# First LayerNorm statistics in the attention phase: Vector engine loop over the resident input, with the GpSimd staging copies and their semaphores removed

A Trainium2 kernel in raw Bass, reviewed for correctness before it was run.

## The reference

~~~python
import numpy as np
import jax
import jax.numpy as jnp
def _softmax(x, axis=-1):
    return jax.nn.softmax(x, axis=axis)
def _gelu(x):
    return jax.nn.gelu(x, approximate=True)
def _silu(x):
    return jax.nn.silu(x)
def _sigmoid(x):
    return jax.nn.sigmoid(x)
def _layernorm(x, axis=-1, eps=1e-05):
    m = jnp.mean(x, axis=axis, keepdims=True)
    v = jnp.var(x, axis=axis, keepdims=True)
    return (x - m) / jnp.sqrt(v + eps)
def _scatter_add(tgt, idx, src, axis=0):
    return tgt.at[idx].add(src)
def _segment_sum(src, seg, n):
    return jax.ops.segment_sum(src, seg, n)
kernel_name = 'mk_seq_preln_d1_jaxref_r8_9f6566'
def setup_inputs(seed: int=0):
    np.random.seed(seed)
    _w = jnp.asarray
    def _L0_attn_setup():
        import jax, jax.numpy as jnp
        import numpy as np
        DIM = 128
        HEADS = 16
        HEAD_DIM = DIM // HEADS
        B, S = (4, 512)
        key = jax.random.key(seed)
        ks = jax.random.split(key, 8)
        sc = 1.0 / np.sqrt(DIM)
        return {'x': jax.random.normal(ks[0], (B, S, DIM), dtype=jnp.float32), 'Wq': jax.random.normal(ks[1], (DIM, DIM), dtype=jnp.float32) * sc, 'Wk': jax.random.normal(ks[2], (DIM, DIM), dtype=jnp.float32) * sc, 'Wv': jax.random.normal(ks[3], (DIM, DIM), dtype=jnp.float32) * sc, 'Wp': jax.random.normal(ks[4], (DIM, DIM), dtype=jnp.float32) * sc, 'bp': jnp.zeros((DIM,), dtype=jnp.float32), 'conv_w': jax.random.normal(ks[5], (DIM, 3), dtype=jnp.float32) * (1.0 / np.sqrt(3.0)), 'conv_b': jnp.zeros((DIM,), dtype=jnp.float32)}
    _L0_attn_in = _L0_attn_setup()
    def _L0_ffn_setup():
        import jax, jax.numpy as jnp
        import numpy as np
        B, L, D = (1, 256, 128)
        E, H, G, K = (64, 32, 64, 16)
        def _grouped_routing_scores(router_scores):
            T, En = router_scores.shape
            Tq = T // G
            budget = Tq * K
            order = jnp.argsort(-router_scores, axis=0)
            sorted_vals = jnp.take_along_axis(router_scores, order, axis=0)
            group_score = sorted_vals.reshape(Tq, G, En).sum(axis=1)
            _, top_flat = jax.lax.top_k(group_score.reshape(-1), budget)
            gmask = jnp.zeros((Tq * En,), bool).at[top_flat].set(True).reshape(Tq, En)
            mask_sorted = jnp.broadcast_to(gmask[:, None, :], (Tq, G, En)).reshape(T, En)
            mask = jnp.zeros((T, En), bool).at[order, jnp.arange(En)[None, :]].set(mask_sorted)
            fs = jnp.where(mask, router_scores, 0.0)
            return fs / (fs.sum(axis=-1, keepdims=True) + 1e-06)
        key = jax.random.key(seed)
        ks = jax.random.split(key, 6)
        s = lambda k, shape, scale: jax.random.normal(k, shape, jnp.float32) * scale
        return {'x': jax.random.normal(ks[0], (B, L, D), jnp.float32), 'Wr': s(ks[1], (D, E), D ** (-0.5)), 'br': jnp.zeros((E,), jnp.float32), 'Wup': s(ks[2], (E, D, H), D ** (-0.5)), 'bup': jnp.zeros((E, H), jnp.float32), 'Wgate': s(ks[3], (E, D, H), D ** (-0.5)), 'bgate': jnp.zeros((E, H), jnp.float32), 'Wdown': s(ks[4], (E, H, D), H ** (-0.5)), 'bdown': jnp.zeros((E, D), jnp.float32)}
    _L0_ffn_in = _L0_ffn_setup()
    _d = {'L0_attn_x': _L0_attn_in['x'], 'L0_attn_Wq': _L0_attn_in['Wq'], 'L0_attn_Wk': _L0_attn_in['Wk'], 'L0_attn_Wv': _L0_attn_in['Wv'], 'L0_attn_Wp': _L0_attn_in['Wp'], 'L0_attn_bp': _L0_attn_in['bp'], 'L0_attn_conv_w': _L0_attn_in['conv_w'], 'L0_attn_conv_b': _L0_attn_in['conv_b'], 'L0_ffn_Wr': _L0_ffn_in['Wr'], 'L0_ffn_br': _L0_ffn_in['br'], 'L0_ffn_Wup': _L0_ffn_in['Wup'], 'L0_ffn_bup': _L0_ffn_in['bup'], 'L0_ffn_Wgate': _L0_ffn_in['Wgate'], 'L0_ffn_bgate': _L0_ffn_in['bgate'], 'L0_ffn_Wdown': _L0_ffn_in['Wdown'], 'L0_ffn_bdown': _L0_ffn_in['bdown']}
    _x0 = _d['L0_attn_x']
    _d['L0_attn_x'] = jax.random.normal(jax.random.fold_in(jax.random.key(seed), 1), (16, 512, 128), dtype=_x0.dtype)
    del _x0
    return _d
def reference(L0_attn_x, L0_attn_Wq, L0_attn_Wk, L0_attn_Wv, L0_attn_Wp, L0_attn_bp, L0_attn_conv_w, L0_attn_conv_b, L0_ffn_Wr, L0_ffn_br, L0_ffn_Wup, L0_ffn_bup, L0_ffn_Wgate, L0_ffn_bgate, L0_ffn_Wdown, L0_ffn_bdown):
    def _L0_attn_ref(x, Wq, Wk, Wv, Wp, bp, conv_w, conv_b):
        import jax, jax.numpy as jnp
        import numpy as np
        DIM = 128
        HEADS = 16
        HEAD_DIM = DIM // HEADS
        B, S = (4, 512)
        b, s, d = x.shape
        def split_heads(t):
            return t.reshape(b, s, HEADS, HEAD_DIM).transpose(0, 2, 1, 3)
        q = split_heads(x @ Wq.T)
        k = split_heads(x @ Wk.T)
        v = split_heads(x @ Wv.T)
        q = jax.nn.elu(q) + 1.0
        k = jax.nn.elu(k) + 1.0
        kv_state = jnp.einsum('bhnd,bhne->bhde', k, v)
        k_state = k.sum(axis=2)
        attn_out = jnp.einsum('bhnd,bhde->bhne', q, kv_state)
        denom = jnp.maximum(jnp.einsum('bhnd,bhd->bhn', q, k_state), 1e-06)[..., None]
        attn_out = (attn_out / denom).transpose(0, 2, 1, 3).reshape(b, s, d)
        xp = jnp.pad(x, ((0, 0), (1, 1), (0, 0)))
        local = xp[:, :-2, :] * conv_w[:, 0] + xp[:, 1:-1, :] * conv_w[:, 1] + xp[:, 2:, :] * conv_w[:, 2] + conv_b
        return (attn_out + local) @ Wp.T + bp
    def _L0_ffn_ref(x, Wr, br, Wup, bup, Wgate, bgate, Wdown, bdown):
        import jax, jax.numpy as jnp
        import numpy as np
        B, L, D = (1, 256, 128)
        E, H, G, K = (64, 32, 64, 16)
        def _grouped_routing_scores(router_scores):
            T, En = router_scores.shape
            Tq = T // G
            budget = Tq * K
            order = jnp.argsort(-router_scores, axis=0)
            sorted_vals = jnp.take_along_axis(router_scores, order, axis=0)
            group_score = sorted_vals.reshape(Tq, G, En).sum(axis=1)
            _, top_flat = jax.lax.top_k(group_score.reshape(-1), budget)
            gmask = jnp.zeros((Tq * En,), bool).at[top_flat].set(True).reshape(Tq, En)
            mask_sorted = jnp.broadcast_to(gmask[:, None, :], (Tq, G, En)).reshape(T, En)
            mask = jnp.zeros((T, En), bool).at[order, jnp.arange(En)[None, :]].set(mask_sorted)
            fs = jnp.where(mask, router_scores, 0.0)
            return fs / (fs.sum(axis=-1, keepdims=True) + 1e-06)
        Bx, Lx, Dx = x.shape
        xt = x.reshape(-1, Dx)
        router_scores = jax.nn.softmax(xt @ Wr + br, axis=-1)
        fs = _grouped_routing_scores(router_scores)
        up = jnp.einsum('td,edh->teh', xt, Wup) + bup
        gate = jnp.einsum('td,edh->teh', xt, Wgate) + bgate
        h = jax.nn.silu(up) * gate * fs[:, :, None]
        out = jnp.einsum('teh,ehd->td', h, Wdown) + fs @ bdown
        return out.reshape(Bx, Lx, Dx)
    x = L0_attn_x
    x = x + _L0_attn_ref(_layernorm(x, axis=-1), L0_attn_Wq, L0_attn_Wk, L0_attn_Wv, L0_attn_Wp, L0_attn_bp, L0_attn_conv_w, L0_attn_conv_b)
    x = x + _L0_ffn_ref(_layernorm(x, axis=-1), L0_ffn_Wr, L0_ffn_br, L0_ffn_Wup, L0_ffn_bup, L0_ffn_Wgate, L0_ffn_bgate, L0_ffn_Wdown, L0_ffn_bdown)
    return x
_drawn_inputs = setup_inputs
def setup_inputs(seed=0):
    import zlib
    import numpy as np
    out = dict(_drawn_inputs(seed))
    spreads = {'L0_attn_bp': (0.0, 0.1),
     'L0_attn_conv_b': (0.0, 0.1),
     'L0_ffn_br': (0.0, 0.368),
     'L0_ffn_bup': (0.0, 0.652),
     'L0_ffn_bgate': (0.0, 0.659),
     'L0_ffn_bdown': (0.0, 0.395)}
    factors = {'L0_attn_Wq': 5.029, 'L0_attn_Wk': 2.685}
    for name, (base, spread) in spreads.items():
        noise = np.random.default_rng([zlib.crc32(name.encode()), seed]).standard_normal(out[name].shape)
        drawn = base * np.exp(spread * noise) if base else spread * noise
        out[name] = jnp.asarray(drawn.astype(out[name].dtype))
    for name, factor in factors.items():
        out[name] = (out[name] * factor).astype(out[name].dtype)
    return out
~~~

## The kernel before

This version passed the check below.

Parts that the change does not touch are left out, as marked.

~~~python
from contextlib import ExitStack
import concourse.bass as bass
from concourse import mybir
F32 = mybir.dt.float32
F32R = mybir.dt.float32r
I32 = mybir.dt.int32
ALU = mybir.AluOpType
ACT = mybir.ActivationFunctionType
AX_X = mybir.AxisListType.X
P = 128
BATCH, SEQ = 16, 512
TOK = BATCH * SEQ
TT = SEQ // P
NT = TOK // P
HEADS, HD = 16, 8
E, H = 64, 32
CH = E * H // P
EPC = P // H
GROUP, KEEP = 64, 16
NG = TOK // GROUP
BUDGET = NG * KEEP
HALF = TOK // 2
HB = BATCH // 2
LN_EPS = 1e-5
DEN_EPS = 1e-6
SAMPLE = HALF // 4
LEVELS = (1.0 / E, 1.25 / E)
LEVEL_ROUNDS = 4
SPREAD = 0.025
SLACK = 40.0
ROUNDS = 1
CHUNK = 32
FOUND = HALF // CHUNK * 8
RUN = 256
WG = 2 * RUN // GROUP
ROUND = float(1 << 23)
ABOVE = 1e6
C_ID, C_BLOCK, C_ONES, C_PAIR, C_IOTA, C_TRI, C_HEAD, C_SEL = 0, 128, 256, 384, 512, 640, 704, 720
C_END = C_SEL + CH * P
V_CONV, V_CONVB, V_BUP, V_BGATE = 0, 3, 4, 4 + CH
V_END = 4 + 2 * CH
ONE = 1
def start_semaphores(nc, sems, zeros=()):
    with nc.Block() as block:
        @block.vector
        def _(dve):
            for s in zeros:
                dve.sem_clear(s)
        @block.sync
        def _(sp):
            for s in sems[0::3]:
                sp.sem_clear(s)
                sp.sem_inc(s, ONE)
        @block.scalar
        def _(act):
            for s in sems[1::3]:
                act.sem_clear(s)
                act.sem_inc(s, ONE)
        @block.tensor
        def _(pe):
            for s in sems[2::3]:
                pe.sem_clear(s)
                pe.sem_inc(s, ONE)
def fold_statistics(dve, st, tmp, mean, chain):
    dve.tensor_tensor(tmp[:, 0, :], st[:, :, 1], st[:, :, 4], ALU.add).then_inc(chain, 1)
    dve.tensor_tensor(tmp[:, 1, :], st[:, :, 1], st[:, :, 4], ALU.subtract).then_inc(chain, 1)
    dve.tensor_tensor(tmp[:, 2, :], st[:, :, 2], st[:, :, 5], ALU.add).then_inc(chain, 1)
    dve.wait_ge(chain, ONE + 3)
    dve.tensor_scalar(mean[:, :], tmp[:, 0, :], 0.5, None, ALU.mult).then_inc(chain, 1)
    dve.tensor_tensor(tmp[:, 3, :], tmp[:, 1, :], tmp[:, 1, :], ALU.mult).then_inc(chain, 1)
    dve.wait_ge(chain, ONE + 5)
    dve.scalar_tensor_tensor(tmp[:, 4, :], tmp[:, 3, :], P / 4.0, tmp[:, 2, :], ALU.mult, ALU.add).then_inc(chain, 1)
def run_slots(eng, slot):
    n = BATCH // 2
    slot((0, 0), None, None)
    slot((0, 1), (0, 0), None)
    with eng.Fori(0, n - 1) as i:
        slot((i + 1, 0), (i, 1), (i, 0))
        slot((i + 1, 1), (i + 1, 0), (i, 1))
    slot(None, (n - 1, 1), (n - 1, 0))
    slot(None, None, (n - 1, 1))
def attention_phase(nc, x, wqT, wkvT, wpT, bp, cst, par, xres, st):
    sems = []
    with ExitStack() as ctx:
        def sb(name, shape, dt=F32):
            return ctx.enter_context(nc.sbuf_tensor(name, shape, dt))
        def sb2(name, shape, dt=F32):
            return [sb(f"{name}{u}", shape, dt) for u in range(2)]
        def ps2(name, shape):
            return [ctx.enter_context(nc.psum_tensor(f"{name}{u}", shape, F32)) for u in range(2)]
        def sem(name):
            sems.append(ctx.enter_context(nc.semaphore(name)))
            return sems[-1]
        def sem2(name):
            return [sem(f"{name}{u}") for u in range(2)]
        wq_sb = sb("wq_sb", [P, P])
        wkv_sb = sb("wkv_sb", [P, 2 * P])
        wp_sb = sb("wp_sb", [P, P])
        bp_sb = sb("bp_sb", [1, SEQ])
        rstd = sb("rstd", [P, NT])
        std = sb("std", [P, NT])
        tmp = sb("tmp", [P, 5, NT])
        mean = sb("mean", [P, NT])
        x2s = sb2("x2s", [P, TT, P])
        bst = sb2("bst", [P, TT, 6])
        stat = sb2("stat", [P, 2, TT])
        xn = sb2("xn", [P, TT, P])
        xnT = sb2("xnT", [P, SEQ + 2])
        eq = sb2("eq", [P, SEQ])
        rq = sb2("rq", [P, SEQ])
        ek = sb2("ek", [P, TT, P])
        rk = sb2("rk", [P, TT, P])
        qT = sb2("qT", [P, SEQ])
        kk = sb2("kk", [P, TT, P])
        v1 = sb2("v1", [P, TT, P + 1])
        loc0 = sb2("loc0", [P, SEQ])
        loc1 = sb2("loc1", [P, SEQ])
        loc2 = sb2("loc2", [P, SEQ])
        kvs = sb2("kvs", [P, P + HEADS])
        den = sb2("den", [P, TT, HEADS])
        rden = sb2("rden", [P, TT, HEADS])
        att = sb2("att", [P, TT, P])
        yT = sb2("yT", [P, SEQ])
        psT = ps2("psT", [P, SEQ])
        psQ = ps2("psQ", [P, SEQ])
        psKV = ps2("psKV", [P, TT, 2 * P])
        x_in = [sem(f"x_in{k}") for k in range(4)]
        w_in = sem("w_in")
        staged = sem2("staged")
        bn1_done = sem2("bn1_done")
        st1_done = sem2("st1_done")
        st2_done = sem2("st2_done")
        var_done = sem("var_done")
        x2_kept = sem2("x2_kept")
        std_done = sem("std_done")
        rstd_done = sem("rstd_done")
        pads_done = sem("pads_done")
        stat_done = sem2("stat_done")
        xn_ready = sem2("xn_ready")
        xT_ps = sem2("xT_ps")
        xnT_ready = sem2("xnT_ready")
        q_ps = sem2("q_ps")
        kv_ps = sem2("kv_ps")
        q_act = sem2("q_act")
        kv_act = sem2("kv_act")
        loc0_ready = sem2("loc0_ready")
        loc1_ready = sem2("loc1_ready")
        loc2_ready = sem2("loc2_ready")
        q_ready = sem2("q_ready")
        k_ready = sem2("k_ready")
        kvs_ps = sem2("kvs_ps")
        kvs_ready = sem2("kvs_ready")
        at_ps = sem2("at_ps")
        den_done = sem2("den_done")
        rden_done = sem2("rden_done")
        at_ready = sem2("at_ready")
        aT_ps = sem2("aT_ps")
        y_ready = sem2("y_ready")
        o_ps = sem2("o_ps")
        x2_ready = sem2("x2_ready")
        bn2_done = sem2("bn2_done")
        NX = 4
        start_semaphores(nc, sems)
        block = ctx.enter_context(nc.Block())
        @block.sync
        def _(sp):
            xt = x.rearrange("b (j p) d -> p (b j) d", p=P)
            for k in range(NX):
                n = NT // NX
                sp.dma_start(xres[:, k * n:(k + 1) * n, :], xt[:, k * n:(k + 1) * n, :]).then_inc(x_in[k], 16)
        @block.gpsimd
        def _(pool):
            for u in range(2):
                pool.memset(xnT[u][:, 0:1], 0.0).then_inc(pads_done, 1)
                pool.memset(xnT[u][:, SEQ + 1:SEQ + 2], 0.0).then_inc(pads_done, 1)
                pool.memset(v1[u][:, :, P:P + 1], 1.0).then_inc(pads_done, 1)
            for k in range(NX):
                pool.wait_ge(x_in[k], ONE + 16)
                with pool.Fori(k * BATCH // NX // 2, (k + 1) * BATCH // NX // 2) as i:
                    for u in range(2):
                        pool.wait_ge(bn1_done[u], ONE + TT * i)
                        pool.tensor_copy(x2s[u][:, :, :], xres[:, bass.ds((2 * i + u) * TT, TT), :]).then_inc(staged[u], 1)
            with pool.Fori(0, BATCH // 2) as i:
                for u in range(2):
                    pool.wait_ge(x2_ready[u], ONE + i + 1)
                    pool.tensor_copy(xres[:, bass.ds((2 * i + u) * TT, TT), :], x2s[u][:, :, :]).then_inc(x2_kept[u], 1)
        @block.scalar
        def _(act):
            for dst, src in ((wq_sb[:, :], wqT), (wkv_sb[:, :], wkvT), (wp_sb[:, :], wpT), (bp_sb[:, :], bp)):
                act.dma_start(dst, src).then_inc(w_in, 16)
            act.wait_ge(var_done, ONE + 6)
            act.activation(std[:, :], tmp[:, 4, :], ACT.Sqrt, bias=par[:, V_END:V_END + 1],
                           scale=1.0 / P).then_inc(std_done, 1)
            act.wait_ge(pads_done, ONE + 6)
            def slot(ahead, front, back):
                if front:
                    i, u = front
                    act.wait_ge(xT_ps[u], ONE + i + 1)
                    act.wait_ge(loc2_ready[u], ONE + i)
                    act.activation(xnT[u][:, 1:SEQ + 1], psT[u][:, :], ACT.Copy).then_inc(xnT_ready[u], 1)
                    act.wait_ge(q_ps[u], ONE + i + 1)
                    act.wait_ge(q_ready[u], ONE + i)
                    act.activation(eq[u][:, :], psQ[u][:, :], ACT.Exp).then_inc(q_act[u], 1)
                    act.activation(rq[u][:, :], psQ[u][:, :], ACT.Relu).then_inc(q_act[u], 1)
                    act.wait_ge(kv_ps[u], ONE + i + 1)
                    act.wait_ge(k_ready[u], ONE + i)
                    act.activation(ek[u][:, :, :], psKV[u][:, :, 0:P], ACT.Exp).then_inc(kv_act[u], 1)
                    act.activation(rk[u][:, :, :], psKV[u][:, :, 0:P], ACT.Relu).then_inc(kv_act[u], 1)
                    act.wait_ge(kvs_ps[u], ONE + i)
                    act.activation(v1[u][:, :, 0:P], psKV[u][:, :, P:2 * P], ACT.Copy).then_inc(kv_act[u], 1)
                    act.wait_ge(xnT_ready[u], ONE + i + 1)
                    act.wait_ge(loc1_ready[u], ONE + i)
                    act.activation(loc0[u][:, :], xnT[u][:, 1:SEQ + 1], ACT.Identity,
                                   bias=par[:, V_CONVB:V_CONVB + 1],
                                   scale=par[:, V_CONV + 1:V_CONV + 2]).then_inc(loc0_ready[u], 1)
            run_slots(act, slot)
        @block.tensor
        def _(pe):
            pe.wait_ge(w_in, ONE + 64)
            def turn_rows(i, u):
                pe.wait_ge(xn_ready[u], ONE + TT * i + TT)
                pe.wait_ge(y_ready[u], ONE + i)
                for j in range(TT):
                    mm = pe.transpose(psT[u][:, j * P:(j + 1) * P], xn[u][:, j, :], cst[:, C_ID:C_ID + P])
                mm.then_inc(xT_ps[u], 1)
            def query(i, u):
                pe.wait_ge(xnT_ready[u], ONE + i + 1)
                pe.wait_ge(x2_ready[u], ONE + i)
                pe.matmul(psQ[u][:, :], wq_sb[:, :], xnT[u][:, 1:SEQ + 1],
                          start=True, stop=True).then_inc(q_ps[u], 1)
            def key_value(i, u):
                pe.wait_ge(at_ready[u], ONE + i)
                for j in range(TT):
                    mm = pe.matmul(psKV[u][:, j, :], xnT[u][:, 1 + j * P:1 + (j + 1) * P], wkv_sb[:, :],
                                   start=True, stop=True)
                mm.then_inc(kv_ps[u], 1)
            def states(i, u):
                pe.wait_ge(k_ready[u], ONE + i + 1)
                pe.wait_ge(kv_act[u], ONE + 3 * i + 3)
                for j in range(TT):
                    mm = pe.matmul(psKV[u][:, 0, 0:P + 1], kk[u][:, j, :], v1[u][:, j, :],
                                   start=(j == 0), stop=(j == TT - 1))
                mm.then_inc(kvs_ps[u], 1)
            def attend(i, u):
                pe.wait_ge(kvs_ready[u], ONE + 2 * i + 2)
                pe.wait_ge(q_ready[u], ONE + i + 1)
                for j in range(TT):
                    mm = pe.matmul(psKV[u][:, j, 0:P + HEADS], qT[u][:, j * P:(j + 1) * P], kvs[u][:, :],
                                   start=True, stop=True)
                mm.then_inc(at_ps[u], 1)
            def turn_attention(i, u):
                pe.wait_ge(at_ready[u], ONE + i + 1)
                for j in range(TT):
                    mm = pe.transpose(psT[u][:, j * P:(j + 1) * P], att[u][:, j, :], cst[:, C_ID:C_ID + P])
                mm.then_inc(aT_ps[u], 1)
            def project(i, u):
                pe.wait_ge(y_ready[u], ONE + i + 1)
                for j in range(TT):
                    mm = pe.matmul(psQ[u][:, j * P:(j + 1) * P], yT[u][:, j * P:(j + 1) * P], wp_sb[:, :],
                                   start=False, stop=(j == TT - 1))
                mm.then_inc(o_ps[u], 1)
            def slot(ahead, front, back):
                if front:
                    turn_rows(*front)
                if back:
                    states(*back)
                    i, u = back
                    pe.wait_ge(q_act[u], ONE + 2 * i + 2)
                    pe.matmul(psQ[u][:, :], cst[0:1, C_ONES:C_ONES + P], bp_sb[:, :], start=True, stop=False)
                if front:
                    query(*front)
                if back:
                    attend(*back)
                if front:
                    key_value(*front)
                if back:
                    turn_attention(*back)
                    project(*back)
            run_slots(pe, slot)
        @block.vector
        def _(dve):
            with dve.Fori(0, BATCH // 2) as i:
                for u in range(2):
                    dve.wait_ge(staged[u], ONE + i + 1)
                    dve.wait_ge(st1_done[u], ONE + i)
                    for j in range(TT):
                        dve.bn_stats(bst[u][:, j, :], x2s[u][:, j, :]).then_inc(bn1_done[u], 1)
                for u in range(2):
                    dve.wait_ge(bn1_done[u], ONE + TT * i + TT)
                    dve.tensor_scalar(st[:, bass.ds((2 * i + u) * TT, TT), :], bst[u][:, :, :], 1.0, None,
                                      ALU.mult).then_inc(st1_done[u], 1)
            for u in range(2):
                dve.wait_ge(st1_done[u], ONE + BATCH // 2)
            fold_statistics(dve, st, tmp, mean, var_done)
            dve.wait_ge(std_done, ONE + 1)
            dve.reciprocal(rstd[:, :], std[:, :]).then_inc(rstd_done, 1)
            dve.wait_ge(rstd_done, ONE + 1)
            def normalise(i, u):
                t0 = (2 * i + u) * TT
                dve.wait_ge(xn_ready[u], ONE + TT * i)
                dve.tensor_scalar(stat[u][:, 0, :], mean[:, bass.ds(t0, TT)], 1.0, None,
                                  ALU.mult).then_inc(stat_done[u], 1)
                dve.tensor_scalar(stat[u][:, 1, :], rstd[:, bass.ds(t0, TT)], 1.0, None,
                                  ALU.mult).then_inc(stat_done[u], 1)
                dve.wait_ge(stat_done[u], ONE + 2 * i + 2)
                dve.wait_ge(xT_ps[u], ONE + i)
                for j in range(TT):
                    dve.tensor_scalar(xn[u][:, j, :], xres[:, bass.ds(t0 + j, 1), :], stat[u][:, 0, j:j + 1],
                                      stat[u][:, 1, j:j + 1], ALU.subtract, ALU.mult).then_inc(xn_ready[u], 1)
            def feature_maps(i, u):
                dve.wait_ge(q_act[u], ONE + 2 * i + 2)
                dve.wait_ge(at_ps[u], ONE + i)
                dve.scalar_tensor_tensor(qT[u][:, :], eq[u][:, :], 1.0, rq[u][:, :],
                                         ALU.min, ALU.add).then_inc(q_ready[u], 1)
                dve.wait_ge(kv_act[u], ONE + 3 * i + 2)
                dve.wait_ge(kvs_ps[u], ONE + i)
                dve.scalar_tensor_tensor(kk[u][:, :, :], ek[u][:, :, :], 1.0, rk[u][:, :, :],
                                         ALU.min, ALU.add).then_inc(k_ready[u], 1)
            def first_tap(i, u):
                dve.wait_ge(loc0_ready[u], ONE + i + 1)
                dve.wait_ge(loc2_ready[u], ONE + i)
                dve.scalar_tensor_tensor(loc1[u][:, :], xnT[u][:, 0:SEQ], par[:, V_CONV:V_CONV + 1],
                                         loc0[u][:, :], ALU.mult, ALU.add).then_inc(loc1_ready[u], 1)
            def last_tap(i, u):
                dve.wait_ge(loc1_ready[u], ONE + i + 1)
                dve.wait_ge(y_ready[u], ONE + i)
                dve.scalar_tensor_tensor(loc2[u][:, :], xnT[u][:, 2:SEQ + 2], par[:, V_CONV + 2:V_CONV + 3],
                                         loc1[u][:, :], ALU.mult, ALU.add).then_inc(loc2_ready[u], 1)
            def mask_states(i, u):
                dve.wait_ge(kvs_ps[u], ONE + i + 1)
                dve.wait_ge(at_ps[u], ONE + i)
                dve.tensor_tensor(kvs[u][:, 0:P], psKV[u][:, 0, 0:P], cst[:, C_BLOCK:C_BLOCK + P],
                                  ALU.mult).then_inc(kvs_ready[u], 1)
                dve.tensor_scalar(kvs[u][:, P:P + HEADS], cst[:, C_HEAD:C_HEAD + HEADS],
                                  psKV[u][:, 0, P:P + 1], None, ALU.mult).then_inc(kvs_ready[u], 1)
            def divide(i, u):
                dve.wait_ge(at_ps[u], ONE + i + 1)
                dve.wait_ge(rden_done[u], ONE + i)
                dve.tensor_scalar(den[u][:, :, :], psKV[u][:, :, P:P + HEADS], 1e-6, None,
                                  ALU.max).then_inc(den_done[u], 1)
                dve.wait_ge(den_done[u], ONE + i + 1)
                dve.wait_ge(at_ready[u], ONE + i)
                dve.reciprocal(rden[u][:, :, :], den[u][:, :, :]).then_inc(rden_done[u], 1)
                dve.wait_ge(rden_done[u], ONE + i + 1)
                dve.wait_ge(aT_ps[u], ONE + i)
                dve.tensor_tensor(att[u][:, :, :].rearrange("p j (h e) -> p j h e", e=HD),
                                  psKV[u][:, :, 0:P].rearrange("p j (h e) -> p j h e", e=HD),
                                  rden[u][:, :, :].unsqueeze(3).broadcast_to([P, TT, HEADS, HD]),
                                  ALU.mult).then_inc(at_ready[u], 1)
            def add_local(i, u):
                dve.wait_ge(aT_ps[u], ONE + i + 1)
                dve.wait_ge(loc2_ready[u], ONE + i + 1)
                dve.wait_ge(o_ps[u], ONE + i)
                dve.tensor_tensor(yT[u][:, :], psT[u][:, :], loc2[u][:, :], ALU.add).then_inc(y_ready[u], 1)
            def add_residual(i, u):
                dve.wait_ge(o_ps[u], ONE + i + 1)
                dve.wait_ge(x2_kept[u], ONE + i)
                dve.tensor_tensor(x2s[u][:, :, :], psQ[u][:, :].rearrange("p (j d) -> p j d", d=P),
                                  xres[:, bass.ds((2 * i + u) * TT, TT), :], ALU.add).then_inc(x2_ready[u], 1)
            def statistics(i, u):
                dve.wait_ge(x2_ready[u], ONE + i + 1)
                dve.wait_ge(st2_done[u], ONE + i)
                for j in range(TT):
                    dve.bn_stats(bst[u][:, j, :], x2s[u][:, j, :]).then_inc(bn2_done[u], 1)
                dve.wait_ge(bn2_done[u], ONE + TT * i + TT)
                dve.tensor_scalar(st[:, bass.ds((2 * i + u) * TT, TT), :], bst[u][:, :, :], 1.0, None,
                                  ALU.mult).then_inc(st2_done[u], 1)
            def slot(ahead, front, back):
                if back:
                    mask_states(*back)
                    first_tap(*back)
                if ahead:
                    normalise(*ahead)
                if back:
                    divide(*back)
                    last_tap(*back)
                    add_local(*back)
                if front:
                    feature_maps(*front)
                if back:
                    add_residual(*back)
                    statistics(*back)
            run_slots(dve, slot)
def router_phase(nc, wr, br, cst, par, xres, st, xH, xL, score, xsave):
    sems = []
    with ExitStack() as ctx:
        def sb(name, shape, dt=F32):
            return ctx.enter_context(nc.sbuf_tensor(name, shape, dt))
        def sb2(name, shape, dt=F32):
            return [sb(f"{name}{u}", shape, dt) for u in range(2)]
        def ps2(name, shape):
            return [ctx.enter_context(nc.psum_tensor(f"{name}{u}", shape, F32)) for u in range(2)]
        def sem(name):
            sems.append(ctx.enter_context(nc.semaphore(name)))
            return sems[-1]
        def sem2(name):
            return [sem(f"{name}{u}") for u in range(2)]
        wr_sb = sb("wr_sb", [P, E])
        br_sb = sb("br_sb", [P, E])
        tmp = sb("r_tmp", [P, 5, NT])
        mean = sb("r_mean", [P, NT])
        std = sb("r_std", [P, NT])
        rstd = sb("r_rstd", [P, NT])
        stat = sb2("r_stat", [P, 2, TT])
        xn = sb2("r_xn", [P, TT, P])
        xT = sb2("r_xT", [P, SEQ])
        lg = sb2("r_lg", [P, TT, E])
        lc = sb2("r_lc", [P, TT, E])
        mx = sb2("r_mx", [P, TT])
        ex = sb2("r_ex", [P, TT, E])
        sm = sb2("r_sm", [P, TT])
        rs = sb2("r_rs", [P, TT])
        pr = sb2("r_pr", [P, TT, E])
        psT = ps2("r_psT", [P, SEQ])
        psR = ps2("r_psR", [P, TT, E])
        psS = ps2("r_psS", [P, TT // 2, P])
        w_in = sem("r_w_in")
        saved = sem("r_saved")
        var_done = sem("r_var_done")
        std_done = sem("r_std_done")
        rstd_done = sem("r_rstd_done")
        stat_done = sem2("r_stat_done")
        xn_ready = sem2("r_xn_ready")
        xT_ps = sem2("r_xT_ps")
        xT_ready = sem2("r_xT_ready")
        xH_ready = sem2("r_xH_ready")
        xL_ready = sem2("r_xL_ready")
        lg_ps = sem2("r_lg_ps")
        lg_done = sem2("r_lg_done")
        mx_done = sem2("r_mx_done")
        lc_done = sem2("r_lc_done")
        ex_done = sem2("r_ex_done")
        sm_done = sem2("r_sm_done")
        rs_done = sem2("r_rs_done")
        pr_done = sem2("r_pr_done")
        pT_ps = sem2("r_pT_ps")
        sc_done = sem2("r_sc_done")
        start_semaphores(nc, sems)
        block = ctx.enter_context(nc.Block())
        @block.sync
        def _(sp):
            sp.dma_start(wr_sb[:, :], wr).then_inc(w_in, 16)
            sp.dma_start(br_sb[:, :], br.partition_broadcast(P)).then_inc(w_in, 16)
            sp.dma_start(xsave, xres[:, :, :]).then_inc(saved, 16)
            sp.wait_ge(saved, ONE + 16)
        @block.scalar
        def _(act):
            act.wait_ge(var_done, ONE + 6)
            act.activation(std[:, :], tmp[:, 4, :], ACT.Sqrt, bias=par[:, V_END:V_END + 1],
                           scale=1.0 / P).then_inc(std_done, 1)
            def slot(ahead, front, back):
                if front:
                    i, u = front
                    act.wait_ge(xT_ps[u], ONE + i + 1)
                    act.wait_ge(lg_ps[u], ONE + i)
                    act.wait_ge(xL_ready[u], ONE + i)
                    act.activation(xT[u][:, :], psT[u][:, :], ACT.Copy).then_inc(xT_ready[u], 1)
                    act.activation(xH[:, bass.ds((i + u * HB) * SEQ, SEQ)], psT[u][:, :],
                                   ACT.Copy).then_inc(xH_ready[u], 1)
                if back:
                    i, u = back
                    act.wait_ge(lc_done[u], ONE + i + 1)
                    act.wait_ge(pr_done[u], ONE + i)
                    act.activation(ex[u][:, :, :], lc[u][:, :, :], ACT.Exp).then_inc(ex_done[u], 1)
                    act.wait_ge(pT_ps[u], ONE + i + 1)
                    dst = score[u * E:(u + 1) * E, bass.ds(i * SEQ, SEQ)].rearrange("e (a r t) -> e a r t", r=2, t=P)
                    for r in range(2):
                        act.activation(dst[:, :, r, :], psS[u][r * E:(r + 1) * E, :, :],
                                       ACT.Copy).then_inc(sc_done[u], 1)
            run_slots(act, slot)
        @block.gpsimd
        def _(pool):
            with pool.Fori(0, HB) as i:
                for u in range(2):
                    pool.wait_ge(xH_ready[u], ONE + i + 1)
                    at = bass.ds((i + u * HB) * SEQ, SEQ)
                    pool.tensor_tensor(xL[:, at], xT[u][:, :], xH[:, at].bitcast(F32),
                                       ALU.subtract).then_inc(xL_ready[u], 1)
        @block.tensor
        def _(pe):
            pe.wait_ge(w_in, ONE + 32)
            def slot(ahead, front, back):
                if front:
                    i, u = front
                    pe.wait_ge(xn_ready[u], ONE + TT * i + TT)
                    pe.wait_ge(xH_ready[u], ONE + i)
                    for j in range(TT):
                        mm = pe.transpose(psT[u][:, j * P:(j + 1) * P], xn[u][:, j, :], cst[:, C_ID:C_ID + P])
                    mm.then_inc(xT_ps[u], 1)
                    pe.wait_ge(xT_ready[u], ONE + i + 1)
# ... lines 491 to 505 left out
        def _(dve):
            fold_statistics(dve, st, tmp, mean, var_done)
            dve.wait_ge(std_done, ONE + 1)
            dve.reciprocal(rstd[:, :], std[:, :]).then_inc(rstd_done, 1)
            dve.wait_ge(rstd_done, ONE + 1)
            dve.wait_ge(w_in, ONE + 32)
            def normalise(i, u):
                t0 = (i + u * HB) * TT
                dve.wait_ge(xn_ready[u], ONE + TT * i)
                dve.tensor_scalar(stat[u][:, 0, :], mean[:, bass.ds(t0, TT)], 1.0, None,
                                  ALU.mult).then_inc(stat_done[u], 1)
                dve.tensor_scalar(stat[u][:, 1, :], rstd[:, bass.ds(t0, TT)], 1.0, None,
                                  ALU.mult).then_inc(stat_done[u], 1)
                dve.wait_ge(stat_done[u], ONE + 2 * i + 2)
                dve.wait_ge(xT_ps[u], ONE + i)
                for j in range(TT):
                    dve.tensor_scalar(xn[u][:, j, :], xres[:, bass.ds(t0 + j, 1), :], stat[u][:, 0, j:j + 1],
                                      stat[u][:, 1, j:j + 1], ALU.subtract, ALU.mult).then_inc(xn_ready[u], 1)
            def shift(i, u):
# ... lines 525 to 613 left out
def routing_phase(nc, wupT, wgateT, wdn, bdn, sel, cst, score, wU, wG, wD, selR, bdR, onesR, w_stage, bd_stage):
    sems = []
    with ExitStack() as ctx:
        def sb(name, shape, dt=F32):
            return ctx.enter_context(nc.sbuf_tensor(name, shape, dt))
        def sem(name):
            sems.append(ctx.enter_context(nc.semaphore(name)))
# ... lines 621 to 653 left out
        G = sb("G", [E, NG])
        M = sb("M", [E, NG])
# ... lines 656 to 678 left out
        psC = ctx.enter_context(nc.psum_tensor("psC", [E, 1], F32))
        psA = ctx.enter_context(nc.psum_tensor("psA", [E, NG], F32))
        psB = ctx.enter_context(nc.psum_tensor("psB", [E, NG], F32))
        psS = ctx.enter_context(nc.psum_tensor("psS", [P, LEVEL_ROUNDS], F32))
        psK = ctx.enter_context(nc.psum_tensor("psK", [P, 2], F32))
        psQ = ctx.enter_context(nc.psum_tensor("psQ", [P, 2], F32))
        psX = ctx.enter_context(nc.psum_tensor("psX", [1, 1], F32))
# ... lines 686 to 780 left out
        def _(dve):
# ... lines 782 to 934 left out
            useless = dve.value_load(miss_all[:, :], min_val=0, max_val=P * HALF)
            with dve.If(useless != 0):
                full = Tally()
                src, dst = score, S0
# ... lines 939 to 1009 left out
            surplus = dve.value_load(excess[:, :], min_val=0, max_val=2 * E * HALF)
            with dve.If(surplus != 0):
                dve.tensor_scalar(S0[:, :], score[:, :], thr, 0.0, ALU.is_equal, ALU.add,
                                  accum_out=same[:, :]).then_inc(tied, 1)
# ... lines 1014 to 1034 left out
def experts_phase(nc, out, xsave, par, cst, score, xH, xL, wU, wG, wD, selR, bdR, onesR):
    sems = []
    with ExitStack() as ctx:
        def sb(name, shape, dt=F32, side="left"):
            return ctx.enter_context(nc.sbuf_tensor(name, shape, dt, side=side))
        def sb2(name, shape, dt=F32):
            return [sb(f"{name}{u}", shape, dt) for u in range(2)]
        def ps2(name, shape):
            return [ctx.enter_context(nc.psum_tensor(f"{name}{u}", shape, F32)) for u in range(2)]
        def sem(name):
            sems.append(ctx.enter_context(nc.semaphore(name)))
# ... lines 1046 to 1062 left out
        psO = ctx.enter_context(nc.psum_tensor("psO", [P, SEQ], F32))
        psT = ctx.enter_context(nc.psum_tensor("psT_e", [P, SEQ], F32))
        fs_high = sem2("fs_high")
        fs_ready = sem2("fs_ready")
        raw_in = [ctx.enter_context(nc.semaphore(f"raw_in{u}")) for u in range(2)]
        xr_in = [ctx.enter_context(nc.semaphore(f"xr_in{u}")) for u in range(2)]
# ... lines 1069 to 1085 left out
        QC = 2 * CH // 4
        LAG = 4
        TURN = LAG + 1
        SUMS = TURN + 3
# ... lines 1090 to 1092 left out
        def _(sp):
            with sp.Fori(0, HB) as i:
                for h in range(2):
                    sp.wait_ge(y_ready[h], ONE + TT * i + TT)
                    sp.dma_start(out_t[bass.ds(i + h * HB, 1)].rearrange("b p j d -> (b p) j d"),
                                 xr[h][:, :, :]).then_inc(y_out[h], 16)
            for h in range(2):
                sp.wait_ge(y_out[h], ONE + 16 * HB)
        @block.gpsimd
        def _(pool):
            with pool.Fori(0, HB) as i:
                for h in range(2):
                    pool.wait_ge(y_out[h], ONE + 16 * i)
                    for part in (0, E):
                        pool.dma_start(raw[h][part:part + E, :],
                                       score[h * E:(h + 1) * E, bass.ds(i * SEQ, SEQ)]).then_inc(raw_in[h], 16)
                    pool.dma_start(xr[h][:, :, :], xsave[:, bass.ds((i + h * HB) * TT, TT), :]).then_inc(xr_in[h], 16)
                    pool.wait_ge(raw_in[h], 32 * i + 32)
                    pool.tensor_tensor(fs[h][:, :], raw[h][:, :], cst[:, C_ONES:C_ONES + 1].broadcast_to([P, SEQ]),
# ... lines 1112 to 1116 left out
        def run_pairs(eng, step):
            for g in range(2 * CH):
                step(0, g, True)
            with eng.Fori(1, HB) as i:
                for g in range(2 * CH):
                    step(i, g, False)
# ... lines 1123 to 1160 left out
        def _(pe):
            def products(i, g):
                h, c = g // CH, g % CH
                p, n = g % 2, i * CH + g // 2
                tok = bass.ds((i + h * HB) * SEQ, SEQ)
                lo, hi = c * P, (c + 1) * P
                if c == 0:
# ... lines 1168 to 1271 left out
def build(nc, a, out):
    with ExitStack() as ctx:
        def sb(name, shape, dt=F32):
            return ctx.enter_context(nc.sbuf_tensor(name, shape, dt))
        cst = sb("cst", [P, C_SEL])
        par = sb("par", [P, V_END + 1])
        st = sb("st", [P, NT, 6])
        score = sb("score", [P, HALF])
        xsave = nc.dram_tensor("xsave", [P, NT, P], F32).ap()
        tables_in = ctx.enter_context(nc.semaphore("tables_in"))
        eps_set = ctx.enter_context(nc.semaphore("eps_set"))
        with nc.Block() as block:
            @block.sync
            def _(sp):
# ... lines 1286 to 1292 left out
        with nc.sbuf_tensor("xres", [P, NT, P], F32, side="right") as xres:
            attention_phase(nc, a["x"], a["wqT"], a["wkvT"], a["wpT"], a["bp"], cst, par, xres, st)
            xH = sb("xH", [P, TOK], F32R)
            xL = sb("xL", [P, TOK], F32R)
            router_phase(nc, a["wr"], a["br"], cst, par, xres, st, xH, xL, score, xsave)
        wU = sb("wU", [P, 2, E * H], F32R)
        wG = sb("wG", [P, 2, E * H], F32R)
# ... lines 1300 to 1303 left out
        with (nc.sbuf_tensor("w_stage", [P, E * H], F32) as w_stage,
              nc.sbuf_tensor("bd_stage", [P, P], F32) as bd_stage):
# ... lines 1306 to 1308 left out
def constants():
    import numpy as np
    k, m = np.arange(P)[:, None], np.arange(P)[None, :]
    c = np.zeros((P, C_END), np.float32)
# ... lines 1313 to 1322 left out
def kernel(**inputs):
    import numpy as np
    import concourse.bacc as bacc
    from concourse.bass_utils import run_bass_kernel_spmd
    v = {k: np.asarray(x) for k, x in inputs.items()}
# ... lines 1328 to 1330 left out
    arrays = {
# ... lines 1332 to 1335 left out
        "bp": np.tile(attn("bp"), TT).reshape(1, SEQ),
# ... lines 1337 to 1348 left out
    aps = {k: nc.dram_tensor(k + "_dram", x.shape, F32, kind="ExternalInput").ap() for k, x in arrays.items()}
    out = nc.dram_tensor("out_dram", (BATCH, SEQ, P), F32, kind="ExternalOutput").ap()
# ... lines 1351 to 1354 left out
~~~

## The change

The first LayerNorm statistics are now computed directly from the resident input `xres`. Previously GpSimd copied each batch row into `x2s`, and the Vector engine ran `bn_stats` into `bst` and then copied the result into `st`. Now the Vector engine waits for each quarter of the input load and loops over its 16 tiles. Each `bn_stats` reads `xres` and writes `st` at a loop-indexed address, which removes the GpSimd copies, the Vector copies and several semaphores.

~~~diff
--- before.py
+++ after.py
@@ -125,11 +125,9 @@
         psQ = ps2("psQ", [P, SEQ])
         psKV = ps2("psKV", [P, TT, 2 * P])
         x_in = [sem(f"x_in{k}") for k in range(4)]
         w_in = sem("w_in")
-        staged = sem2("staged")
-        bn1_done = sem2("bn1_done")
-        st1_done = sem2("st1_done")
+        bn1_done = sem("bn1_done")
         st2_done = sem2("st2_done")
         var_done = sem("var_done")
         x2_kept = sem2("x2_kept")
         std_done = sem("std_done")
@@ -173,14 +171,8 @@
             for u in range(2):
                 pool.memset(xnT[u][:, 0:1], 0.0).then_inc(pads_done, 1)
                 pool.memset(xnT[u][:, SEQ + 1:SEQ + 2], 0.0).then_inc(pads_done, 1)
                 pool.memset(v1[u][:, :, P:P + 1], 1.0).then_inc(pads_done, 1)
-            for k in range(NX):
-                pool.wait_ge(x_in[k], ONE + 16)
-                with pool.Fori(k * BATCH // NX // 2, (k + 1) * BATCH // NX // 2) as i:
-                    for u in range(2):
-                        pool.wait_ge(bn1_done[u], ONE + TT * i)
-                        pool.tensor_copy(x2s[u][:, :, :], xres[:, bass.ds((2 * i + u) * TT, TT), :]).then_inc(staged[u], 1)
             with pool.Fori(0, BATCH // 2) as i:
                 for u in range(2):
                     pool.wait_ge(x2_ready[u], ONE + i + 1)
                     pool.tensor_copy(xres[:, bass.ds((2 * i + u) * TT, TT), :], x2s[u][:, :, :]).then_inc(x2_kept[u], 1)
@@ -278,20 +270,16 @@
                     project(*back)
             run_slots(pe, slot)
         @block.vector
         def _(dve):
-            with dve.Fori(0, BATCH // 2) as i:
-                for u in range(2):
-                    dve.wait_ge(staged[u], ONE + i + 1)
-                    dve.wait_ge(st1_done[u], ONE + i)
+            for k in range(NX):
+                dve.wait_ge(x_in[k], ONE + 16)
+                with dve.Fori(k * NT // NX // TT, (k + 1) * NT // NX // TT) as i:
                     for j in range(TT):
-                        dve.bn_stats(bst[u][:, j, :], x2s[u][:, j, :]).then_inc(bn1_done[u], 1)
-                for u in range(2):
-                    dve.wait_ge(bn1_done[u], ONE + TT * i + TT)
-                    dve.tensor_scalar(st[:, bass.ds((2 * i + u) * TT, TT), :], bst[u][:, :, :], 1.0, None,
-                                      ALU.mult).then_inc(st1_done[u], 1)
-            for u in range(2):
-                dve.wait_ge(st1_done[u], ONE + BATCH // 2)
+                        t = bass.ds(i * TT + j, 1)
+                        dve.bn_stats(st[:, t, :].rearrange("p o s -> p (o s)"),
+                                     xres[:, t, :].rearrange("p o d -> p (o d)")).then_inc(bn1_done, 1)
+            dve.wait_ge(bn1_done, ONE + NT)
             fold_statistics(dve, st, tmp, mean, var_done)
             dve.wait_ge(std_done, ONE + 1)
             dve.reciprocal(rstd[:, :], std[:, :]).then_inc(rstd_done, 1)
             dve.wait_ge(rstd_done, ONE + 1)
~~~

## The check

The check is the build for the chip, then a run in the instruction-level simulator with its race detector on. The run must end, and the outputs must be finite and agree with the reference within bounds. The ways it can end:

A. it passes
B. a data race: two accesses to the same memory (SBUF, PSUM or DRAM) that nothing orders, a PSUM bank conflict among them
C. a semaphore race: a wait that different increments can meet, or an increment or clear that is not ordered with a wait and can change what the wait sees
D. deadlock or hang: instructions wait on each other for ever, whether the build finds the cycle, the simulator stops, or the run times out
E. NaN or inf turns up in an output or on the way
F. wrong values: finite, but they differ from the reference by more than the check allows
G. a read of memory that was never written or still holds another tile's data, or an access out of bounds
H. the build refuses the kernel: no space, an operand or instruction that the hardware rules do not allow, or a check of the builder such as low-precision accumulation
I. the chip stops the program with an error

## The review, before the run

**Input load against the new reads.** SP loads `xres` in four DMAs of n = 64/4 = 16 tiles, each with its own `x_in[k]`. DVE now executes `dve.wait_ge(x_in[k], ONE + 16)` before loop k, and each `x_in[k]` receives only one DMA's 16 on top of the initial 1. The loop runs `Fori(k * NT // NX // TT, (k + 1) * NT // NX // TT)`, which is i = 4k..4k+3. With `t = bass.ds(i * TT + j, 1)` it covers tiles 16k..16k+15, exactly the chunk awaited. Over all loops t is 0..63, so every row of `st` is written and nothing is out of bounds.

**GpSimd no longer waits on `x_in`.** It still writes `xres` in its copy-back loop, but only after `pool.wait_ge(x2_ready[u], ONE + i + 1)`. DVE raises `x2_ready` in `add_residual`, long after it waited on all four `x_in`. The old code used the same kind of transitive order, with DVE reading `xres` behind `staged`. The new `bn_stats` reads of `xres` are complete by the final `bn1_done` wait, so the later GpSimd writes cannot overtake them.

**Count of `bn1_done`.** There are 4 loops × 4 trips × 4 increments = 64. The wait is `dve.wait_ge(bn1_done, ONE + NT)` = 65, and only DVE increments the semaphore. That wait orders all writes of `st` before `fold_statistics`, which matters because same-engine order alone does not make a DVE read-after-write safe. `fold_statistics` keeps its own chain, and `var_done` still reaches ONE + 6 for ScalarE.

**`st` written again.** `statistics` overwrites `st` rows much later. The first-pass reads of `st` finish by the `chain` wait at ONE + 3, so both the write-after-read and the write-after-write are closed.

**`x2s` and `bst`.** Their first-phase users are gone. The first write to `x2s[u]` is now `add_residual`, behind `x2_kept[u] >= ONE + i`, satisfied at i = 0. `bst[u]` is first written in `statistics`, behind `st2_done[u] >= ONE + i`. Each is written before it is read.

**Semaphore set.** Six semaphores leave and one enters. No use of `staged`, `st1_done` or an indexed `bn1_done` remains in the attention phase. `start_semaphores` distributes whatever is in `sems`, in a block of its own, so a different engine initialising a given semaphore changes nothing.

**Deadlock.** DVE waits only on DMAs that SP issues unconditionally. GpSimd does its pad memsets and goes straight to the copy-back loop. No cycle appears. Dropping GpSimd's earlier loop removes no increment that anyone still awaits.

**Numerics.** The same 128 values per tile go to the same instruction. The old path multiplied the result by 1.0, so the statistics should be identical.

**Shapes.** `st[:, t, :]` is [128, 1, 6] with steps 6 and 1, and `xres[:, t, :]` is [128, 1, 128] with steps 128 and 1. Merging the unit dimension is legal and yields the [P, 6] and [P, 128] operands that the static `bn_stats` calls use. A register-indexed SBUF slice followed by `rearrange` already appears in the router: `score[...bass.ds(i * SEQ, SEQ)].rearrange(...)`.

**Least trusted place.** `dve.bn_stats` now takes register-held addresses for both input and output. Elsewhere dynamic slices feed `tensor_scalar`, `tensor_tensor`, `activation` and copies. The visible `bn_stats` in `statistics` still stays static, through `x2s` and `bst`. That pattern could reflect a limit of the instruction, in which case the build would refuse it.

Against this, the Trainium skill's SBUF page, under operand start alignment, treats a register-held start address as something an engine operand may have, and states no exception for this instruction. The explicit flattening to two dimensions also removes the shape difference that might have required staging. Alignment is safe: fp32 rows of 24 and 512 bytes. SBUF use does not grow.

Chances: A 0.68, B 0.04, C 0.02, D 0.02, E 0.01, F 0.03, G 0.02, H 0.17, I 0.01.

Forecast: A

## The result

The version passed the check.

## Why

The pass agrees with each ordering below. The slips named are not run.

**Load before the read.** The four input DMAs each move 64/4 = 16 tiles and each increments its own `x_in[k]`. The Vector engine executes `dve.wait_ge(x_in[k], ONE + 16)` ahead of loop k. The bounds of that loop, `k * NT // NX // TT` to `(k + 1) * NT // NX // TT`, give i = 4k to 4k+3. With `t = bass.ds(i * TT + j, 1)` the loop touches tiles 16k to 16k+15, exactly the chunk awaited.

Bounds that reached one trip further would read tiles the next DMA may still be writing. One semaphore shared by the four DMAs, with a wait for 16 more before each loop, would also break it: the Trainium skill's DMA page explains that increments of a later transfer can fill the count before an earlier one has fully landed.

**All of `st` before the fold.** Four loops of four trips with four `bn_stats` each raise `bn1_done` 64 times. The fold is preceded by `dve.wait_ge(bn1_done, ONE + NT)`, which is 1 + 64. After `start_semaphores` has set it to 1, only the Vector engine increments this semaphore, so value 65 has one meaning. The wait is needed although producer and consumer share an engine: the Trainium skill's page "VectorE: DVE Perf Modes" reports stale reads between consecutive Vector instructions with no semaphore. Waiting for `ONE + NT - 1` would leave the last tile's statistics unordered with the fold. Waiting for `ONE + NT + 1` would hang, since nothing else raises the count.

**`st` reused.** `statistics` overwrites `st` later in the same phase. The fold's reads of `st` are its first three instructions, and `dve.wait_ge(chain, ONE + 3)` closes them. The per-batch loop then reads `mean` and `rstd`, not `st`.

**`xres` and the GpSimd copy-back.** GpSimd lost its waits on `x_in` and goes from the pad memsets to the loop that writes `xres`. Each write is still behind `pool.wait_ge(x2_ready[u], ONE + i + 1)`. The increment comes from `add_residual`, which the Vector engine issues after all four `x_in` waits and the `bn1_done` wait. Both the load and the new reads of `xres` are therefore finished first. Without the `x2_ready` wait, GpSimd could overwrite rows still being loaded or measured.

**Buffers that lost their first use.** `x2s[u]` is now first written in `add_residual` and then read by `statistics` and the copy-back, both behind `x2_ready`. `bst[u]` is first written by `statistics` and read after `bn2_done`. Neither is read before it is written. The three semaphore names whose pairs were removed or replaced leave no stale use in the attention phase.

**The instruction form.** `bn_stats` took a register-held address on both operands, with the unit dimension merged away by `rearrange`. No `bn_stats` visible in the earlier version did this, so reading alone could not prove that the builder takes it. The pass does.

**Numerics.** Each tile's 128 values go to the same instruction as before. The removed copy into `st` multiplied by 1.0.

The evidence does not settle whether the shorter path is faster, since no timing is shown. It also does not show whether the two-dimensional flattening was required; a three-dimensional operand is not run.

## On a chip

The pass does not show `bn_stats` with register-held input and output addresses running on a chip, and no chip run is shown. The code keeps those addresses at whole fp32 rows of 24 and 512 bytes, so element alignment is not an open point. Any gain in time from dropping the GpSimd copies is also open, because nothing shown measures it.

## The review in hindsight

The forecast was right. The step that decided it was the pair of counts: 16 tiles per `x_in[k]` against four trips of four tiles, and 64 increments of `bn1_done` against `ONE + NT`. Following `x2_ready` back to the `x_in` waits then closed the removal of GpSimd's own wait.

The main doubt, a refused `bn_stats` with dynamic operands, was placed where precedent was thinnest and given 0.17. One supporting step was weak. The review cites the router's `score[...bass.ds(i * SEQ, SEQ)].rearrange(...)` as precedent, but that call splits a dimension on a ScalarE destination. The new code merges a unit dimension on Vector operands. The precedent shows only that a dynamic slice can be rearranged, so the merge rested on its shape being sound, as the review also argued.

## What to carry to other kernels

When a staging copy is removed, list every wait that the copying engine made and show for each that a remaining semaphore chain still carries the same order to that engine's later reads and writes. When several loops feed one semaphore, multiply out loops, trips and increments, add the semaphore's starting value, and compare the sum with the final wait. Check that the tiles each loop touches are exactly those of the DMA it waited for, and keep the wait between a Vector producer and a Vector consumer.
